# A change to a kernel

A Trainium2 kernel in raw Bass. Each change is traced through the code before it is run; then its result is given, and at the end why.

## The inputs

From the reference program:

~~~python
kernel_name = 'mk_lm_tower_d1_tok_ids768_r4_78b94b'
~~~

The reference program's inputs, by name, type and shape:

~~~text
x: int32 [16, 128]
mask_BS_i1_0: int32 [16, 128]
L0_tok_word_emb: float32 [50257, 192]
L0_tok_pos_emb: float32 [512, 192]
L0_tok_type_emb: float32 [2, 192]
L0_tok_ln_gamma: float32 [192]
L0_tok_ln_beta: float32 [192]
L0_attn_w_qkv: float32 [576, 192]
L0_attn_w_proj: float32 [192, 192]
L0_attn_b_proj: float32 [192]
L0_ffn_Wsc: float32 [192, 4]
L0_ffn_bsc: float32 [4]
L0_ffn_W1c: float32 [4, 192, 768]
L0_ffn_b1c: float32 [4, 768]
L0_ffn_W2c: float32 [4, 768, 192]
L0_ffn_b2c: float32 [4, 192]
L0_ffn_Wsu: float32 [192, 4]
L0_ffn_bsu: float32 [4]
L0_ffn_W1u: float32 [4, 192, 768]
L0_ffn_b1u: float32 [4, 768]
L0_ffn_W2u: float32 [4, 768, 192]
L0_ffn_b2u: float32 [4, 192]
~~~

## The kernel

This version passes the check below. Parts that the changes do not touch are left out, as marked.

~~~python
from contextlib import ExitStack
import concourse.bass as bass
from concourse import mybir
F32 = mybir.dt.float32
F16 = mybir.dt.float16
BF16 = mybir.dt.bfloat16
I32 = mybir.dt.int32
ALU = mybir.AluOpType
ACT = mybir.ActivationFunctionType
AX = mybir.AxisListType.X
ds = bass.ds
P = 128
SEQS = 16
NT = SEQS
N = NT * P
D = 192
D2 = D - P
DX = 2 * P
# ... lines 19 to 21 left out
CH = HEADS // RG
QC = CH * P
F = 768
FC = F // P
E = 4
CAP = N // E
LAG = 6
# ... lines 29 to 32 left out
XS = 2.0 ** 11
VS = 2.0 ** -3
UN = 1.0 / (XS * XS)
# ... lines 36 to 44 left out
def upto(engine, semaphore, count):
    if not isinstance(count, int) or count > 0:
        engine.wait_ge(semaphore, count)
def clip(count, most):
    return min(count, most) if isinstance(count, int) else count
def within(i, n):
    return not isinstance(i, int) or 0 <= i < n
def build(nc, ids, types, word, pos, type_emb, gamma, beta, wqkvp, b_proj,
          wr, wexp, b1, b2, xrows, out):
    with ExitStack() as ctx:
        def sb(name, shape, dt):
            return ctx.enter_context(nc.sbuf_tensor(name, shape, dt))
        def sem(name):
            return ctx.enter_context(nc.semaphore(name))
        ident = sb("ident", [P, P], F32)
        before = sb("before", [P, P], F16)
# ... lines 61 to 78 left out
        bproj_sb = sb("bproj_sb", [P, D], F32)
        wr_sb = sb("wr_sb", [P, 2, 2 * E], F32)
        b1_sb = sb("b1_sb", [P, 2 * E, FC], F32)
        b2_sb = sb("b2_sb", [P, 2 * E, D], F32)
        AC = 2 * QC + D + D
        w_hi = sb("w_hi", [P, AC], F16)
        w_lo = sb("w_lo", [P, AC], F16)
        w_mix = sb("w_mix", [P, AC], F16)
        w_tmp = sb("w_tmp", [P, AC], F16)
# ... lines 88 to 94 left out
        row_xs = sb("row_xs", [P, P], F16)
        bias_h = sb("bias_h", [P, 2, D], F16)
        bias_rows = sb("bias_rows", [P, D], F16)
        stats = sb("stats", [P, 3, 6], F32)
        mv = sb("mv", [P, 2, 3, 2], F32)
        vare = sb("vare", [P, 3], F32)
        rstd = sb("rstd", [P, 2, 3], F32)
        xn = sb("xn", [P, 2, DX], F32)
# ... lines 103 to 106 left out
        q_sb = sb("q_sb", [P, 2, QC], F32)
        k_sb = sb("k_sb", [P, 2, QC], F32)
        v_sb = sb("v_sb", [P, 2, HEADS, 2 * HD], F32)
        o_t = sb("o_t", [P, QC], F32)
# ... lines 111 to 121 left out
        x2t = sb("x2t", [P, 2, P], F32)
# ... lines 123 to 146 left out
        late = sb("late", [P, 3, NT, E], F32)
        dropped = sb("dropped", [P, NT], F32)
        ohx = sb("ohx", [P, NT + 1, E], F16)
        ends = sb("ends", [P, 3, 2 * E], F32)
        ge = sb("ge", [P, TC, E - 1], F32)
        tile_e = sb("tile_e", [P, TC], F32)
        pos2 = sb("pos2", [P, NT, E], F32)
        pos3 = sb("pos3", [P, NT, E], F32)
# ... lines 155 to 160 stand in the diff
        scale_c = scale[:, :].rearrange("p (i r) -> p i r", r=2)[:, :, 0]
        st = stage
        bias_f = st[:, 2 * AC:2 * AC + 2 * D].rearrange("p (a d) -> p a d", a=2)
        bias_m = st[:, 2 * AC + 2 * D:2 * AC + 4 * D].rearrange("p (a d) -> p a d", a=2)
        oh_s = st[:, 0:N // 2].bitcast(F16).rearrange("p (t s) -> p t s", t=NT)
        at0 = N // 2 + 3 * F
        oh_t = st[:, at0:at0 + NT * TC].rearrange("p (i t) -> p i t", i=NT)
        oh_m = st[:, at0 + NT * TC:at0 + 2 * NT * TC].bitcast(F16).rearrange("p (i a t) -> p i a t", i=NT, a=2)
# ... lines 169 to 175 left out
        act = st[:, N // 2:N // 2 + 2 * F].rearrange("p (a f) -> p a f", a=2)
        bank = ctx.enter_context(nc.psum_tensor("bank", [P, 8, 512], F32))
        V_BANK, X2_BANK, T_BANK, Q_BANK = 4, 5, 6, 7
        s_ids, s_emb, s_small, s_wqkv, s_biases, s_b2 = sem("s_ids"), sem("s_emb"), sem("s_small"), sem("s_wqkv"), sem("s_biases"), sem("s_b2")
        s_exp = [sem("s_exp0"), sem("s_exp1")]
        s_exp2 = sem("s_exp2")
        s_word = [sem(f"s_word{n}") for n in range(4)]
# ... lines 183 to 185 left out
        s_const, s_pconst, s_types, s_pt = sem("s_const"), sem("s_pconst"), sem("s_types"), sem("s_pt")
        s_bproj, s_add, s_e, s_zero = sem("s_bproj"), sem("s_add"), sem("s_e"), sem("s_zero")
        s_dconst = sem("s_dconst")
        s_whi, s_wsplit, s_ehi, s_esplit = sem("s_whi"), sem("s_wsplit"), sem("s_ehi"), sem("s_esplit")
        s_warm = sem("s_warm")
        s_st = [sem(f"s_st{n}") for n in range(3)]
        s_mv = [sem(f"s_mv{n}") for n in range(3)]
# ... lines 193 to 199 stand in the diff
        s_max = [sem(f"s_max{r}") for r in range(RG)]
        s_P = [sem(f"s_P{r}") for r in range(RG)]
        s_PT = [sem(f"s_PT{r}") for r in range(RG)]
        s_PTe = [sem(f"s_PTe{r}") for r in range(RG)]
        s_OT, s_OB = sem("s_OT"), sem("s_OB")
        s_O, s_rd, s_att = sem("s_O"), sem("s_rd"), sem("s_att")
        s_xn2 = sem("s_xn2")
        s_X2, s_x2t, s_lg = sem("s_X2"), sem("s_x2t"), sem("s_lg")
# ... lines 208 to 215 left out
        s_w1 = sem("s_w1")
        s_XT, s_xhi, s_xlo = sem("s_XT"), sem("s_xhi"), sem("s_xlo")
        s_H = [sem("s_H0"), sem("s_H1")]
        s_g = [sem("s_g0"), sem("s_g1")]
        s_Y, s_yb, s_y = sem("s_Y"), sem("s_yb"), sem("s_y")
        N_CONST = 11
        wide = lambda t: t.rearrange("p t d -> p (t d)")
# ... lines 223 to 229 stand in the diff
                experts[0:1, ds(first, n)], engines=[engine], min_val=0, max_val=2 * E - 1,
                skip_runtime_bounds_check_because="a count of E - 1 comparisons, plus 0 or E")[1]
            for m in range(n):
                found[first + m] = got[m]
        block = ctx.enter_context(nc.Block())
        @block.sync
        def _(sp):
            sp.dma_start(ids_sb[:, :], ids).then_inc(s_ids, 16)
# ... lines 238 to 248 stand in the diff
                upto(sp, s_esplit, 2 * (x - 1))
# ... lines 250 to 255 stand in the diff
                if at_step.get(i - 1, 0) in (1, 3):
                    load_first(at_step[i - 1] // 2 + 2)
                if within(i - 1, 4 * E) and i % 2 == 1:
                    load_second((i - 1) // 2)
                n = i - 3
                if within(n, NT):
                    sp.wait_ge(s_h2, n + 1)
                    upto(sp, s_out0, 16 * n)
                    sp.dma_start(out[ds(n * P, P), :], h2[:, n % 2, :]).then_inc(s_out0, 16)
                n = i - 4
                if within(n, NT):
                    sp.wait_ge(s_xn2, n + 1)
                    upto(sp, s_x, 32 * n)
                    sp.dma_start(xrows[ds(n * P, P), 0:D], xn2[:, n % 2, 0:D]).then_inc(s_x, 16)
                    sp.dma_start(xrows[ds(n * P, P), D:DX], xn2[:, n % 2, P:D]).then_inc(s_x, 16)
            each_step(body)
            sp.dma_start(wide(b2_sb[:, :, :]), b2.broadcast_to([P, 2 * E * D])).then_inc(s_b2, 16)
# ... lines 273 to 275 left out
        def _(pool):
# ... lines 277 to 286 left out
            pool.memset(low_rows[P // 2:P, :], XS).then_inc(s_const, 1)
            pool.wait_ge(s_const, 4)
            pool.iota(low_heads_i[:, :], pattern=[[0, 1]], base=0, channel_multiplier=1).then_inc(s_const, 1)
            def word_rows(n):
                pool.indirect_dma_start(
                    out=h[:, n, :], out_offset=None, in_=word,
                    in_offset=bass.IndirectOffsetOnAxis(ap=ids_sb[:, n:n + 1], axis=0)).then_inc(s_word[n % 4], 16)
            def embedding(n):
                pool.wait_ge(s_word[n % 4], 16 * (n // 4 + 1))
                pool.tensor_tensor(h[:, n, :], h[:, n, :], pos_sb[:, :], ALU.add).then_inc(s_add, 1)
            def roots(n):
                upto(pool, s_mv[0], clip(n + 1, NT))
                upto(pool, s_mv[1], clip(n, NT))
                upto(pool, s_mv[2], n - LAG + 1)
                pool.tensor_scalar(vare[:, :], mv[:, n % 2, :, 1], EPS, None, ALU.add).then_inc(s_ve, 1)
                upto(pool, s_h, clip(n - 1, NT))
                pool.wait_ge(s_ve, n + 1)
                pool.tensor_tensor(rstd[:, n % 2, :], vare[:, :], minus_half[:, :], ALU.pow).then_inc(s_rs, 1)
            def first_norm(n):
                pool.wait_ge(s_rs, n + 2)
                upto(pool, s_T, n - 1)
                at = (n + 1) % 2
                for lo, to in ((0, 0), (P, D)):
                    pool.tensor_scalar(xn[:, n % 2, to:to + D - lo], h[:, n, lo:], mv[:, at, 1, 0:1], rstd[:, at, 1:2],
                                       ALU.subtract, ALU.mult).then_inc(s_xn, 1)
            def second_norm(n):
                pool.wait_ge(s_rs, n + LAG + 1)
                upto(pool, s_X2, n - 1)
                upto(pool, s_x, 32 * (n - 1))
                at = (n + LAG) % 2
                pool.tensor_scalar(xn2[:, n % 2, 0:D], h2[:, n % 2, :], mv[:, at, 2, 0:1], rstd[:, at, 2:3],
                                   ALU.subtract, ALU.mult).then_inc(s_xn2, 1)
            pool.wait_ge(s_ids, 16)
# ... lines 320 to 333 stand in the diff
                    first_norm(i + 3)
                if 3 <= i + 7 < NT:
                    word_rows(i + 7)
                if within(i - 2, NT):
                    second_norm(i - 2)
                if within(i + 6, NT):
                    embedding(i + 6)
            each_step(body)
            pool.wait_ge(s_pperm_in, 1)
            pool.tensor_tensor(oh_m[:, :, 1, 0:TC], oh_t[:, :, 0:TC],
                               scale_c.unsqueeze(2).broadcast_to([P, NT, TC]), ALU.mult).then_inc(s_pperm, 1)
# ... lines 345 to 353 left out
            def scatter(o):
# ... lines 355 to 360 left out
                pool.indirect_dma_start(
                    out=out, out_offset=bass.IndirectOffsetOnAxis(ap=idx_out[:, o:o + 1], axis=0),
                    in_=y[:, o % YB, :], in_offset=None, bounds_check=N - 1, oob_is_err=False,
                    compute_op=ALU.add).then_inc(s_scatter[o % YB], 16)
# ... lines 365 to 374 left out
        def _(act_e):
            act_e.wait_ge(s_wqkv, 32)
            act_e.wait_ge(s_const, 5)
            act_e.activation(w_hi[:, :], st[:, 0:AC], ACT.Copy, scale=XS).then_inc(s_whi, 1)
            act_e.activation(w_tmp[:, :], st[:, AC:2 * AC], ACT.Copy, scale=low_rows[:, :]).then_inc(s_whi, 1)
# ... lines 380 to 382 left out
            def piece_hi(n):
                x = n // 2
                act_e.wait_ge(s_exp[x % 2], 16 * (x // 2 + 1))
                if n % 2 == 0:
                    act_e.activation(e_w[:, x, 0:F], w1_f[:, x % 2, 0:F], ACT.Copy, scale=XS).then_inc(s_ehi, 1)
# ... lines 388 to 391 left out
            def queries(n):
                if within(n, NT):
                    act_e.wait_ge(s_Q, n + 1)
                    act_e.activation(q_sb[:, n % 2, :], bank[:, Q_BANK, 0:QC], ACT.Copy,
# ... lines 396 to 404 left out
            def turned(n, r):
                if within(n, NT):
                    act_e.wait_ge(s_PT[r], n + 1)
                    upto(act_e, s_O, n)
                    act_e.activation(probs_t[:, r, :, :].rearrange("p c k -> p (c k)"),
                                     bank[:, r, 0:QC], ACT.Copy).then_inc(s_PTe[r], 1)
            def rows_hi(n):
                if within(n, NT + 3):
                    act_e.wait_ge(s_T, n + 1)
                    upto(act_e, s_VY, n)
                    lo, hi = (0 if within(n, NT) else DX), (2 * DX if within(n - 3, NT) else DX)
                    act_e.activation(t_hi[:, lo:hi], bank[:, T_BANK, lo:hi], ACT.Copy, scale=XS).then_inc(s_Thi, 1)
# ... lines 417 to 423 stand in the diff
                if within(n, NT):
                    act_e.wait_ge(s_O, n + 1)
                    upto(act_e, s_OB, n)
                    act_e.activation(o_t[:, :], bank[:, Q_BANK, 0:QC], ACT.Copy).then_inc(s_OT, 1)
            def halves_hi(i):
                if i in at_step:
                    piece_hi(at_step[i])
# ... lines 431 to 449 left out
            def expert_hi(t):
                act_e.wait_ge(s_XT, t + 1)
                upto(act_e, s_H[1], t - 1)
                act_e.activation(xg_hi[:, t % 2, :], bank[:, 4, 0:DX], ACT.Copy,
                                 scale=XS).then_inc(s_xhi, 1)
# ... lines 455 to 458 left out
            for t in range(TT):
# ... lines 460 to 468 left out
                for half in range(2):
                    act_e.wait_ge(s_H[half], t + 1)
                    for f in range(half * 3, half * 3 + 3):
                        ins = act_e.activation(
# ... lines 473 to 475 left out
                            scale=UN)
                    ins.then_inc(s_g[half], 1)
        @block.vector
        def _(dve):
            stt = dve.scalar_tensor_tensor
# ... lines 481 to 485 left out
            dve.tensor_scalar(low_heads[:, :], low_heads_i[:, :], UN * SCORE / HD, None, ALU.mult).then_inc(s_dconst, 1)
            dve.memset(mv[:, :, :, :].rearrange("p a m c -> p (a m c)"), 1.0).then_inc(s_zero, 1)
            for n in range(2):
                dve.memset(xn2[:, n, D:DX], 1.0).then_inc(s_zero, 1)
            dve.wait_ge(s_emb, 16 * 3)
            dve.tensor_tensor(pos_sb[:, :], pos_sb[:, :], ty[:, 0, :], ALU.add).then_inc(s_pt, 1)
            dve.tensor_tensor(ty[:, 1, :], ty[:, 1, :], ty[:, 0, :], ALU.subtract).then_inc(s_pt, 1)
            dve.tensor_copy(types_f[:, :], types_sb[:, :]).then_inc(s_types, 1)
# ... lines 494 to 510 stand in the diff
                dve.tensor_tensor(bias_f[:, 1, :], bias_f[:, 1, :], bias_h[:, 1, :], ALU.subtract).then_inc(s_bias, 1)
# ... lines 512 to 524 stand in the diff
                    dve.wait_ge(ready, n + 1)
                    dve.bn_stats(out=stats[:, m, :], in_=source).then_inc(s_st[m], 1)
            def bn_aggr(m, n, at, used, count):
                if within(n, NT):
                    upto(dve, used, count)
                    dve.wait_ge(s_st[m], n + 1)
                    dve.bn_aggr(out=mv[:, at, m, :], in_=stats[:, m, :]).then_inc(s_mv[m], 1)
            def piece_lo(n):
# ... lines 533 to 535 left out
                stt(out=e_w[:, x, F + n % 2 * F:2 * F + n % 2 * F], in0=w1_f[:, x % 2, n % 2 * F:(n % 2 + 1) * F],
                    scalar=XS, in1=high, op0=ALU.mult, op1=ALU.subtract).then_inc(s_esplit, 1)
            def maxima(n, r):
                if within(n, NT):
                    dve.wait_ge(s_S[r // 2], n + 1)
                    upto(dve, s_P[r], n)
                    dve.tensor_reduce(negmax[:, r, :], bank[:, r, 0:QC].rearrange("p (c k) -> p c k", c=CH),
                                      AX, ALU.max, negate=True).then_inc(s_max[r], 1)
            def type_rows(n):
                if within(n, NT):
                    dve.wait_ge(s_add, n + 1)
                    stt(out=h[:, n, :], in0=ty[:, 1, :], scalar=types_f[:, n:n + 1], in1=h[:, n, :], op0=ALU.mult,
                        op1=ALU.add).then_inc(s_e, 1)
            def scaled(n):
                if within(n, NT):
# ... lines 551 to 553 left out
                    stt(out=h[:, n, :], in0=h[:, n, :], scalar=mv[:, n % 2, 0, 0:1], in1=gamma_sb[:, :],
                        op0=ALU.subtract, op1=ALU.mult).then_inc(s_hg, 1)
            def embedded(n):
                if within(n, NT):
                    dve.wait_ge(s_rs, n + 1)
                    dve.wait_ge(s_hg, n + 1)
                    stt(out=h[:, n, :], in0=h[:, n, :], scalar=rstd[:, n % 2, 0:1], in1=beta_sb[:, :],
                        op0=ALU.mult, op1=ALU.add).then_inc(s_h, 1)
            def rows_lo(n):
                if within(n, NT + 3):
                    dve.wait_ge(s_Thi, n + 1)
                    lo, hi = (0 if within(n, NT) else DX), (2 * DX if within(n - 3, NT) else DX)
                    stt(out=t_lo[:, lo:hi], in0=bank[:, T_BANK, lo:hi], scalar=XS, in1=t_hi[:, lo:hi],
                        op0=ALU.mult, op1=ALU.subtract).then_inc(s_Tlo, 1)
            def keys_out(n):
                if within(n, NT):
                    dve.wait_ge(s_K, n + 1)
                    upto(dve, s_S[RG - 1], n - 1)
                    dve.tensor_scalar(k_sb[:, n % 2, :], bank[:, T_BANK, 0:QC], UN, None, ALU.mult).then_inc(s_k, 1)
            def values_out(n):
                if within(n, NT):
                    dve.wait_ge(s_VY, n + 1)
                    upto(dve, s_O, n - 1)
                    dve.tensor_scalar(v_sb[:, n % 2, :, 0:HD],
                                      bank[:, V_BANK, 0:D].rearrange("p (h e) -> p h e", h=HEADS),
                                      UN * VS, None, ALU.mult).then_inc(s_v, 1)
            def normalised(n):
                if within(n, NT):
                    dve.wait_ge(s_OB, n + 1)
                    o = bank[:, X2_BANK, 0:QC].rearrange("p (h e) -> p h e", h=HEADS)
# ... lines 584 to 586 left out
                    for h0, at in ((0, 0), (P // HD, D)):
                        g = HEADS - h0
                        dve.tensor_tensor(att[:, at:at + g * HD].rearrange("p (h e) -> p h e", h=g),
                                          o[:, h0:HEADS, 0:HD], rden[:, h0:HEADS, :].broadcast_to([P, g, HD]),
                                          ALU.mult).then_inc(s_att, 1)
            def residual(n):
                if within(n, NT):
                    dve.wait_ge(s_VY, n + 4)
                    upto(dve, s_out0, 16 * (n - 1))
                    upto(dve, s_xn2, n - 1)
                    stt(out=h2[:, n % 2, :], in0=bank[:, V_BANK, D:2 * D], scalar=UN / VS,
# ... lines 598 to 606 stand in the diff
            def maxima(n, r):
                if within(n, NT):
                    dve.wait_ge(s_S[r], n + 1)
                    upto(dve, s_P[r], n)
                    dve.tensor_reduce(negmax[:, r, :], bank[:, r, 0:QC].rearrange("p (c k) -> p c k", c=CH),
                                      AX, ALU.max, negate=True).then_inc(s_max[r], 1)
            def stats_of_e(n):
                bn_stats(0, h[:, n % NT, :], s_e, n)
            def stats_of_h(n):
# ... lines 616 to 625 stand in the diff
                normalised(i - 1)
                type_rows(i + 4)
                scaled(i + 3)
                halves_lo(i)
                embedded(i + 3)
                stats_of_e(i + 4)
                stats_of_h(i + 3)
                residual(i - 2)
# ... lines 634 to 647 stand in the diff
                for ins in written:
                    ins.then_inc(s_r, 1)
                count[0] += len(written)
                dve.wait_ge(s_r, count[0])
            by_router = logits[:, :, :].rearrange("p i (r e) -> p (i r) e", r=2)
            spread = lambda t, n: t.unsqueeze(2).broadcast_to([P, n, E])
            in_order = lambda t, n: t.unsqueeze(1).broadcast_to([P, n, E])
            common = pmax[:, :].rearrange("p (i r) -> p i r", r=2)[:, :, 0]
# ... lines 656 to 659 left out
            own(dve.memset(ohx[:, NT, :], 0.0),
                dve.memset(passed[:, 0, :, STEPS], 0.0),
                dve.memset(ends[:, :, 0:E], 0.0))
            dve.wait_ge(s_const, N_CONST)
            dve.wait_ge(s_lg, NT)
            own(dve.tensor_reduce(top[:, :], by_router, AX, ALU.max))
            dve.tensor_tensor(lg[:, :, :], by_router, spread(top[:, :], R2), ALU.subtract).then_inc(s_shifted, 1)
            dve.wait_ge(s_shifted, 1)
            own(stt(out=chosen[:, :, :], in0=lg[:, :, :], scalar=0.0, in1=in_order(ranked[:, :], R2),
                    op0=ALU.is_ge, op1=ALU.mult))
            own(dve.tensor_reduce(first[:, :], chosen[:, :, :], AX, ALU.max))
            dve.tensor_tensor(ohx[:, 0:NT, :], chosen_c, spread(first_c, NT), ALU.is_equal).then_inc(s_ohx, 1)
            own(dve.tensor_tensor(oh[:, :, :], chosen[:, :, :], spread(first[:, :], R2), ALU.is_equal))
            dve.wait_ge(s_ex, 1)
            own(dve.tensor_reduce(den[:, :], ex[:, :, :], AX, ALU.add),
                dve.tensor_reduce(ex_max[:, :], ex[:, :, :], AX, ALU.max))
            def probabilities_1():
# ... lines 677 to 684 stand in the diff
                own(stt(out=late[:, 0, :, :], in0=bank[:, 7, 0:NT * E].rearrange("p (i e) -> p i e", e=E),
                        scalar=float(CAP), in1=rkx[:, 0:NT, :], op0=ALU.is_ge, op1=ALU.mult),
                    dve.tensor_tensor(late[:, 1, :, :], under[:, :, :], oh_r[:, :, 0, :], ALU.mult))
                own(dve.tensor_tensor(late[:, 2, :, :], late[:, 0, :, :], late[:, 1, :, :], ALU.add))
                own(dve.tensor_reduce(dropped[:, :], late[:, 2, :, :], AX, ALU.add))
                dve.tensor_tensor(ohx[:, 0:NT, :], oh_r[:, :, 1, :], spread(dropped[:, :], NT),
                                  ALU.mult).then_inc(s_ohx, 1)
            def route_kept():
                dve.wait_ge(s_ohx, 2)
                own(dve.tensor_reduce(valid[:, :], ohx[:, 0:NT, :], AX, ALU.add))
                own(dve.tensor_tensor(tokv[:, :], token1[:, :], valid[:, :], ALU.mult),
                    dve.tensor_tensor(scv[:, :], scale_r[:, :, 1], valid[:, :], ALU.mult))
            pre = bank[:, 7, 0:NT * E].rearrange("p (i e) -> p i e", e=E)
            def route_ranks(u):
                dve.wait_ge(s_pre, u + 1)
                own(dve.tensor_tensor(pos3[:, :, :], pre, ohx[:, 0:NT, :], ALU.mult),
                    dve.tensor_tensor(held[:, :, :], bank[:, 7, NT * E:(NT + 1) * E].unsqueeze(2).broadcast_to([P, E, NT]),
                                      iota_r[:, :].unsqueeze(1).broadcast_to([P, E, NT]), ALU.is_gt))
                with nc.allow_low_precision(reason="sums of one whole number and zeros"):
                    own(dve.tensor_reduce(ends[:, 0, E:], held[:, :, :], AX, ALU.add),
                        dve.tensor_reduce(slot_i[:, 0, :], pos3[:, :, :], AX, ALU.add))
# ... lines 706 to 712 stand in the diff
                with nc.allow_low_precision(reason="sums of one whole number and zeros"):
                    own(dve.tensor_reduce(slot_i[:, 1, :], pos3[:, :, :], AX, ALU.add))
                own(dve.tensor_scalar(slot_hi[:, :], slot_i[:, 1, :], 7, None, ALU.logical_shift_right))
            def route_experts(u):
                n_t, t0 = (TC, 0) if u == 0 else (TU, TC)
                own(dve.tensor_tensor(ge[:, 0:n_t, :], iota_t[:, 0:n_t].unsqueeze(2).broadcast_to([P, n_t, E - 1]),
                                      ends[:, 2, E:2 * E - 1].unsqueeze(1).broadcast_to([P, n_t, E - 1]), ALU.is_ge))
                own(dve.tensor_reduce(tile_e[:, 0:n_t], ge[:, 0:n_t, :], AX, ALU.add))
                own(dve.tensor_scalar(experts[0:1, t0:t0 + n_t], tile_e[0:1, 0:n_t], float(E * u), None, ALU.add))
            def one_hot_hi(u):
                n_t = TC if u == 0 else TU
                ins = dve.tensor_tensor(oh_t[:, :, 0:n_t], slot_hi[:, :].unsqueeze(2).broadcast_to([P, NT, n_t]),
                                        iota_t[:, 0:n_t].unsqueeze(1).broadcast_to([P, NT, n_t]), ALU.is_equal)
                if u == 0:
                    ins.then_inc(s_pperm_in, 1)
                    dve.wait_ge(s_pperm_in, 1)
# ... lines 729 to 735 stand in the diff
                                         value.unsqueeze(2).broadcast_to([P, NT, n_t]), ALU.mult)
            def route_out(u):
                n_t, t0 = (TC, 0) if u == 0 else (TU, TC)
                dve.wait_ge(s_inv, u + 1)
                dve.tensor_scalar(idx_in[:, t0:t0 + n_t], bank[:, 7, 256:256 + n_t], -1.0, 0.0, ALU.add,
                                  ALU.max).then_inc(s_route, 1)
                own(dve.tensor_copy(inv[:, :, 0:n_t],
                                    bank[:, 7, 256:256 + 2 * n_t].rearrange("p (a t) -> p a t", a=2)))
                own(dve.tensor_scalar(empty[:, 0:n_t], inv[:, 0, 0:n_t], 0.0, float(2 * N), ALU.is_equal, ALU.mult),
                    dve.tensor_copy(slot_scale[:, t0:t0 + n_t], inv[:, 1, 0:n_t]))
                own(stt(out=out_f[:, 0:n_t], in0=inv[:, 0, 0:n_t], scalar=-1.0, in1=empty[:, 0:n_t],
                        op0=ALU.add, op1=ALU.add))
                dve.tensor_copy(idx_out[:, t0:t0 + n_t], out_f[:, 0:n_t]).then_inc(s_route_out, 1)
            probabilities_1()
            probabilities_2()
# ... lines 751 to 756 stand in the diff
            route_experts(0)
            route_out(0)
            def thresholds(level):
                now, old = level % 2, (level - 1) % 2
                if level > 0:
                    dve.wait_ge(s_cnt, level)
                    own(stt(out=passed[:, old, :, 0:STEPS],
                            in0=bank[:, 6, 0:E * STEPS].rearrange("p (e m) -> p e m", e=E), scalar=float(CAP),
                            in1=cand[:, old, :, :], op0=ALU.is_ge, op1=ALU.mult))
                    own(dve.tensor_reduce(passed[:, now, :, STEPS], passed[:, old, :, :], AX, ALU.max))
                if level < LEVELS:
                    own(stt(out=cand[:, now, :, :], in0=iota_m[:, :].unsqueeze(1).broadcast_to([P, E, STEPS]),
                            scalar=2.0 ** (-3 - 4 * level),
                            in1=passed[:, now, :, STEPS:].broadcast_to([P, E, STEPS]), op0=ALU.mult, op1=ALU.add))
                    dve.tensor_tensor(above[:, now, :, :].rearrange("p i (e m) -> p i e m", e=E),
                                      keys[:, :, :].unsqueeze(3).broadcast_to([P, NT, E, STEPS]),
                                      cand[:, now, :, :].unsqueeze(1).broadcast_to([P, NT, E, STEPS]),
                                      ALU.is_ge).then_inc(s_above, 1)
            def ranks_in():
                limit = passed[:, LEVELS % 2, :, STEPS].unsqueeze(1).broadcast_to([P, NT, E])
                own(dve.tensor_tensor(over[:, :, :], keys[:, :, :], limit, ALU.is_gt),
                    dve.tensor_tensor(same[:, :, :], keys[:, :, :], limit, ALU.is_equal),
                    dve.tensor_tensor(under[:, :, :], keys[:, :, :], limit, ALU.is_lt))
                own(dve.tensor_reduce(n_over[:, :], over[:, :, :].rearrange("p i e -> p e i"), AX, ALU.add))
                own(dve.tensor_copy(rkx[:, NT, :], n_over[:, :]))
                dve.tensor_tensor(rkx[:, 0:NT, :], same[:, :, :], oh_r[:, :, 0, :], ALU.mult).then_inc(s_rkx, 1)
# ... lines 783 to 785 left out
            def rows_lo(t):
                dve.wait_ge(s_xhi, t + 1)
                stt(out=xg_lo[:, t % 2, :], in0=bank[:, 4, 0:DX], scalar=XS,
                    in1=xg_hi[:, t % 2, :], op0=ALU.mult, op1=ALU.subtract).then_inc(s_xlo, 1)
            def rows_out(o):
# ... lines 791 to 794 left out
                dve.tensor_tensor(yb[:, :], bank[:, 5, 0:D], wide(b2_sb[:, ds(found[o], 1), :]), ALU.add).then_inc(s_yb, 1)
# ... lines 796 to 798 left out
                dve.tensor_scalar(y[:, o % YB, :], yb[:, :], slot_scale[:, o:o + 1], None, ALU.mult).then_inc(s_y, 1)
# ... lines 800 to 804 left out
            own(dve.tensor_tensor(keys[:, :, :], oh_r[:, :, 0, :], spread(common, NT), ALU.mult))
# ... lines 806 to 836 left out
        def _(pe):
            pe.wait_ge(s_const, 5)
            def transposed(b, at, rows):
                pe.transpose(bank[:, b, at:at + P], rows[:, 0:P], ident[:, :])
                return pe.transpose(bank[:, b, at + P:at + DX], rows[:, P:DX], ident[:, :])
            def five(out_ap, terms):
                for n, (lhs, rhs) in enumerate(terms):
                    ins = pe.matmul(out_ap, lhs, rhs, start=(n == 0), stop=(n == 4))
                return ins
            def parts(col, n):
                return w_hi[:, col:col + n], w_lo[:, col:col + n], w_mix[:, col:col + n]
# ... lines 848 to 865 left out
            def heads_of(base_col, b, done):
                for c in range(CH):
                    hi, lo, mix = parts(base_col + c * P, P)
                    ins = five(bank[:, b, c * P:(c + 1) * P],
                               ((hi, x0h), (lo, x0h), (hi, x0l), (mix, x1h), (mix, x1l)))
# ... lines 871 to 877 left out
            def embedded_t(n, first):
                if within(n, NT + 3):
                    if first:
                        upto(pe, s_k, clip(n, NT))
                        upto(pe, s_Tlo, n)
                    if within(n, NT):
                        pe.wait_ge(s_xn, 2 * n + 2)
                        ins = transposed(T_BANK, 0, xn[:, n % 2, :])
                        if not first or n < 3:
                            ins.then_inc(s_T, 1)
            def attended_t(n, first):
                if within(n, NT):
                    if first:
                        upto(pe, s_k, clip(n + 3, NT))
                        upto(pe, s_Tlo, n + 3)
                    pe.wait_ge(s_att, 2 * (n + 1))
                    ins = transposed(T_BANK, DX, att[:, :])
                    if not first or n + 3 >= NT:
                        ins.then_inc(s_T, 1)
# ... lines 897 to 903 stand in the diff
            def weighted(n):
                if within(n, NT):
                    for r in range(RG):
                        pe.wait_ge(s_PTe[r], n + 1)
                    pe.wait_ge(s_v, n + 2)
                    pe.wait_ge(s_q, clip(n + 2, NT))
                    upto(pe, s_OT, n)
# ... lines 911 to 916 left out
            def keys_of(n):
                if within(n, NT):
                    pe.wait_ge(s_Tlo, n + 1)
                    if n == 0:
                        pe.wait_ge(s_wsplit, 2)
                    heads_of(QC, T_BANK, s_K)
            def queries_of(n):
                if within(n, NT):
                    upto(pe, s_OT, n - 1)
                    heads_of(0, Q_BANK, s_Q)
            def turned_back(n):
# ... lines 928 to 941 stand in the diff
                                   ((x0h, hi), (x0h, lo), (x0l, hi), (x1h, mix), (x1l, mix)))
                    if within(m - 3, NT):
                        pe.wait_ge(s_Tlo, m + 1)
                        if m == 3:
                            pe.wait_ge(s_bias, 9)
                        hi, lo, mix = parts(2 * QC + D, D)
                        to = bank[:, V_BANK, D:2 * D]
                        pe.matmul(to, row_xs[:, :], bias_rows[:, :], start=True, stop=False)
# ... lines 950 to 973 stand in the diff
                keys_of(i + 1)
                turn(i, 0)
                turned_back(i - 1)
                queries_of(i + 1)
                turn(i, 1)
            each_step(body)
            def counts(of, done):
                at = bank[:, 7, 0:(NT + 1) * E]
                pe.matmul(at, before[:, :], of[:, :, :].rearrange("p i e -> p (i e)"), start=True, stop=False)
                for n in range(NT):
                    pe.matmul(bank[:, 7, (n + 1) * E:(NT + 1) * E], ones[:, :],
                              of[:, n:n + 1, :].broadcast_to([P, NT - n, E]), start=False, stop=False,
                              skip_group_check=True)
                ins = pe.matmul(at, ones[:, :], of[:, NT:, :].broadcast_to([P, NT + 1, E]), start=False, stop=True)
                ins.then_inc(done, 1)
            def invert(u):
# ... lines 990 to 993 left out
                at = bank[:, 7, 256:256 + 2 * n_t].rearrange("p (a t) -> p a t", a=2)
                for n in range(NT):
                    ins = pe.matmul(at, oh_s[:, n, :], oh_m[:, n, :, 0:n_t], start=(n == 0), stop=(n == NT - 1))
# ... lines 997 to 1011 left out
            for t in range(TT + 1):
# ... lines 1013 to 1032 left out
                if t < TT:
# ... lines 1034 to 1037 left out
                    for half in range(2):
                        upto(pe, s_g[half], t - 1)
                        for f in range(3 * half, 3 * half + 3):
                            hi, lo, mix = (w1[:, par, n * F + f * P:n * F + (f + 1) * P] for n in range(3))
                            ins = five(bank[:, 2 * par + half, (f % 3) * P:(f % 3 + 1) * P],
                                       ((hi, x0h), (lo, x0h), (hi, x0l), (mix, x1h), (mix, x1l)))
                        ins.then_inc(s_H[half], 1)
                if 0 <= t - 1:
# ... lines 1046 to 1048 left out
                    to = bank[:, 5, 0:D]
                    for c in range(FC):
                        ins = pe.matmul(to, act[:, 1 - par, c * P:(c + 1) * P],
# ... lines 1052 to 1054 left out
_ORDER = ["ids", "types", "word", "pos", "type_emb", "gamma", "beta", "wqkvp", "b_proj", "wr", "wexp", "b1", "b2"]
def kernel(**inputs):
# ... lines 1057 to 1069 left out
    laid["b_proj"] = a["L0_attn_b_proj"][None]
# ... lines 1071 to 1073 left out
    twice = [np.repeat(w[:, n * D:(n + 1) * D].reshape(D, HEADS, 1, HD), 2, axis=2).reshape(D, QC)
# ... lines 1075 to 1097 left out
~~~

## The check

Each version is built for the chip and then run in the instruction-level simulator with its race detector on. The run must end, and the outputs must be finite and agree with the reference within bounds. A version can fail by a data race, a semaphore race, a deadlock, NaN or inf, wrong values, a read of memory that it has not written, or a refusal by the build. The simulator fills memory that was never written with NaN and refuses most reads of bytes that still belong to an earlier tile.

## Change 1, to the kernel above

~~~diff
--- before.py
+++ after.py
@@ -155,6 +155,7 @@
         slot_i = sb("slot_i", [P, 2, NT], I32)
         slot_hi = sb("slot_hi", [P, NT], I32)
         slot_lo = sb("slot_lo", [P, NT], I32)
+        slot_lf = sb("slot_lf", [P, NT], F32)
         valid = sb("valid", [P, NT], F32)
         tokv = sb("tokv", [P, NT], F32)
         scv = sb("scv", [P, NT], F32)
@@ -193,7 +194,7 @@
         s_ve, s_rs = sem("s_ve"), sem("s_rs")
         s_hg, s_h, s_bias, s_xn = sem("s_hg"), sem("s_h"), sem("s_bias"), sem("s_xn")
         s_T, s_Thi, s_Tlo = sem("s_T"), sem("s_Thi"), sem("s_Tlo")
-        s_Q, s_K, s_VY, s_R = sem("s_Q"), sem("s_K"), sem("s_VY"), sem("s_R")
+        s_Q, s_K, s_VY = sem("s_Q"), sem("s_K"), sem("s_VY")
         s_q, s_k = sem("s_q"), sem("s_k")
         s_v, s_h2 = sem("s_v"), sem("s_h2")
         s_S = [sem(f"s_S{r}") for r in range(RG)]
@@ -223,7 +224,7 @@
         def each_step(body):
             for i in range(-9, NT + 9):
                 body(i)
-        at_step = {i: n for n, i in enumerate((-2, -1, 1, 3, 5, 7, 9, 11))}
+        at_step = {i: n for n, i in enumerate((1, 3, 5, 7, 9, 11, 13, 15))}
         at_tile = {i: 2 * E + n for n, i in enumerate((8, 11, 12, 13, 14, 15, 16, 17))}
         def lookup(engine, found, first, n):
             got = nc.values_load_multi_w_load_instructions(
@@ -238,11 +239,12 @@
             sp.dma_start(pos_sb[:, :], pos).then_inc(s_emb, 16)
             sp.dma_start(wide(ty[:, :, :]), type_emb.broadcast_to([P, 2 * D])).then_inc(s_emb, 16)
             sp.dma_start(types_sb[:, :], types).then_inc(s_emb, 16)
-            sp.dma_start(bproj_sb[:, :], b_proj.broadcast_to([P, D])).then_inc(s_bproj, 16)
             sp.dma_start(gamma_sb[:, :], gamma.broadcast_to([P, D])).then_inc(s_small, 16)
             sp.dma_start(beta_sb[:, :], beta.broadcast_to([P, D])).then_inc(s_small, 16)
+            sp.wait_ge(s_word[0], 16)
             sp.dma_start(st[:, 0:AC], wqkvp[0]).then_inc(s_wqkv, 16)
             sp.dma_start(st[:, AC:2 * AC], wqkvp[1]).then_inc(s_wqkv, 16)
+            sp.dma_start(bproj_sb[:, :], b_proj.broadcast_to([P, D])).then_inc(s_bproj, 16)
             sp.dma_start(wr_sb[:, :, :], wr).then_inc(s_biases, 16)
             sp.dma_start(b1_sb[:, :, :], b1).then_inc(s_biases, 16)
             def load_first(x):
@@ -250,6 +252,7 @@
                 sp.dma_start(w1_f[:, x % 2, :], wexp[:, x * WE:x * WE + 2 * F]).then_inc(s_exp[x % 2], 16)
             def load_second(x):
                 sp.dma_start(e_2[:, x, :], wexp[:, x * WE + 2 * F:(x + 1) * WE]).then_inc(s_exp2, 16)
+            sp.wait_ge(s_wqkv, 32)
             load_first(0)
             load_first(1)
             def body(i):
@@ -320,14 +323,28 @@
             word_rows(0)
             word_rows(1)
             word_rows(2)
+            pool.wait_ge(s_pt, 2)
+            pool.wait_ge(s_zero, 3)
+            embedding(0)
+            embedding(1)
+            roots(0)
+            embedding(2)
+            roots(1)
+            word_rows(3)
+            roots(2)
+            first_norm(1)
+            embedding(3)
+            word_rows(4)
+            word_rows(5)
+            embedding(4)
             for table, pattern, base, each in ((iota_s, [[1, P]], 0, 0), (iota_t, [[1, TC]], 0, 0),
                                                (token1, [[P, NT]], 1, 1), (iota_m, [[1, STEPS]], 1, 0),
                                                (ranked, [[-1, E]], E, 0), (iota_r, [[P, NT]], 0, 0)):
                 pool.iota(table[:, :], pattern=pattern, base=base, channel_multiplier=each,
                           allow_small_or_imprecise_dtypes=True).then_inc(s_const, 1)
-            pool.wait_ge(s_pt, 2)
-            pool.wait_ge(s_zero, 3)
             def body(i):
+                if i < -1:
+                    return
                 if within(i + 4, NT + LAG):
                     roots(i + 4)
                 if within(i + 3, NT):
@@ -417,7 +434,7 @@
             def second_rows(n):
                 if within(n, NT):
                     act_e.wait_ge(s_X2, n + 1)
-                    upto(act_e, s_R, n)
+                    upto(act_e, s_VY, n + 5)
                     act_e.activation(x2t[:, :, :].rearrange("p a t -> p (a t)"), bank[:, X2_BANK, 0:DX],
                                      ACT.Copy).then_inc(s_x2t, 1)
             def attended(n):
@@ -494,17 +511,24 @@
             dve.wait_ge(s_pt, 2)
             dve.wait_ge(s_types, 1)
             dve.wait_ge(s_zero, 3)
-            def projection_bias():
-                dve.wait_ge(s_bproj, 16)
-                dve.memset(row_xs[:, :], XS).then_inc(s_bias, 1)
-                dve.tensor_scalar(bias_f[:, 0, :], bproj_sb[:, :], VS / UN / XS, None, ALU.mult).then_inc(s_bias, 1)
-                dve.wait_ge(s_bias, 2)
-                dve.tensor_copy(bias_h[:, 0, :], bias_f[:, 0, :]).then_inc(s_bias, 1)
+            def projection_bias(part):
+                if part == 0:
+                    dve.wait_ge(s_bproj, 16)
+                    dve.memset(row_xs[:, :], XS).then_inc(s_bias, 1)
+                    dve.tensor_scalar(bias_f[:, 0, :], bproj_sb[:, :], VS / UN / XS, None, ALU.mult).then_inc(s_bias, 1)
+                    dve.wait_ge(s_bias, 2)
+                    dve.tensor_copy(bias_h[:, 0, :], bias_f[:, 0, :]).then_inc(s_bias, 1)
+                if part == 1:
+                    projection_bias_1()
+                if part == 2:
+                    projection_bias_2()
+            def projection_bias_1():
                 dve.wait_ge(s_bias, 3)
                 dve.tensor_tensor(bias_f[:, 1, :], bias_f[:, 0, :], bias_h[:, 0, :], ALU.subtract).then_inc(s_bias, 1)
                 dve.tensor_scalar(bias_m[:, 0, :], bias_h[:, 0, :], ident[:, 0:1], None, ALU.mult).then_inc(s_bias, 1)
                 dve.wait_ge(s_bias, 5)
                 dve.tensor_copy(bias_h[:, 1, :], bias_f[:, 1, :]).then_inc(s_bias, 1)
+            def projection_bias_2():
                 dve.wait_ge(s_bias, 6)
                 stt(out=bias_m[:, 1, :], in0=bias_h[:, 1, :], scalar=ident[:, 1:2], in1=bias_m[:, 0, :], op0=ALU.mult,
                     op1=ALU.add).then_inc(s_bias, 1)
@@ -512,13 +536,13 @@
                 dve.wait_ge(s_bias, 8)
                 stt(out=bias_rows[:, :], in0=bias_f[:, 1, :], scalar=ident[:, 2:3], in1=bias_m[:, 1, :], op0=ALU.mult,
                     op1=ALU.add).then_inc(s_bias, 1)
-            def split_lo():
+            def split_lo(a, b):
                 dve.wait_ge(s_whi, 1)
-                stt(out=w_lo[:, :], in0=st[:, 0:AC], scalar=XS, in1=w_hi[:, :], op0=ALU.mult,
+                stt(out=w_lo[:, a:b], in0=st[:, a:b], scalar=XS, in1=w_hi[:, a:b], op0=ALU.mult,
                     op1=ALU.subtract).then_inc(s_wsplit, 1)
-            def split_mix():
+            def split_mix(a, b):
                 dve.wait_ge(s_whi, 2)
-                stt(out=w_mix[:, :], in0=st[:, AC:2 * AC], scalar=XS, in1=w_tmp[:, :], op0=ALU.mult,
+                stt(out=w_mix[:, a:b], in0=st[:, AC + a:AC + b], scalar=XS, in1=w_tmp[:, a:b], op0=ALU.mult,
                     op1=ALU.subtract).then_inc(s_wsplit, 1)
             def bn_stats(m, source, ready, n):
                 if within(n, NT):
@@ -598,9 +622,9 @@
                         in1=h[:, n, :], op0=ALU.mult, op1=ALU.add).then_inc(s_h2, 1)
             def logits_out(n):
                 if within(n, NT):
-                    dve.wait_ge(s_R, n + 1)
+                    dve.wait_ge(s_VY, n + 6)
                     dve.tensor_copy(wide(logits[:, ds(n, 1), :]),
-                                    bank[:, X2_BANK, QC:QC + 2 * E]).then_inc(s_lg, 1)
+                                    bank[:, V_BANK, QC:QC + 2 * E]).then_inc(s_lg, 1)
             def halves_lo(i):
                 if i in at_step:
                     piece_lo(at_step[i])
@@ -616,10 +640,17 @@
                 bn_stats(1, h[:, n % NT, :], s_h, n)
             def stats_of_h2(n):
                 bn_stats(2, h2[:, n % 2, :], s_h2, n)
+            def first_rows():
+                dve.wait_ge(s_rs, 2)
+                for lo, to in ((0, 0), (P, D)):
+                    dve.tensor_scalar(xn[:, 0, to:to + D - lo], h[:, 0, lo:], mv[:, 1, 1, 0:1], rstd[:, 1, 1:2],
+                                      ALU.subtract, ALU.mult).then_inc(s_xn, 1)
             def body(i):
+                if i == -2:
+                    first_rows()
                 bn_aggr(2, i - 3, (i - 3 + LAG) % 2, s_xn2, i - 3 - 1)
+                maxima(i, 3)
                 logits_out(i - 5)
-                maxima(i, 3)
                 maxima(i, 2)
                 values_out(i)
                 keys_out(i + 1)
@@ -634,14 +665,17 @@
                 bn_aggr(1, i + 3, (i + 3 + 1) % 2, s_xn, 2 * (i + 3 - 1))
                 stats_of_h2(i - 2)
                 bn_aggr(0, i + 4, (i + 4) % 2, s_rs, i + 4 - 1)
+                if i == -2:
+                    split_lo(0, 2 * QC)
+                    split_mix(0, 2 * QC)
                 maxima(i + 1, 0)
                 rows_lo(i + 2)
                 maxima(i + 1, 1)
-                if i == -3:
-                    split_lo()
-                    split_mix()
-                if i == -1:
-                    projection_bias()
+                if i == -2:
+                    split_lo(2 * QC, AC)
+                    split_mix(2 * QC, AC)
+                if i in (-1, 0, 1):
+                    projection_bias(i + 1)
             each_step(body)
             count = [1]
             def own(*written):
@@ -677,8 +711,9 @@
                 own(dve.reciprocal(rec[:, :], den[:, :]))
             def probabilities_2():
                 own(dve.tensor_tensor(pmax[:, :], ex_max[:, :], rec[:, :], ALU.mult))
+            def probabilities_3():
                 own(dve.reciprocal(pm_rec[:, :], pmax[:, :]))
-            def probabilities_3():
+            def probabilities_4():
                 own(dve.tensor_tensor(scale[:, :], pmax[:, :], pm_rec[:, :], ALU.mult))
             def route_in():
                 dve.wait_ge(s_rank, 1)
@@ -706,7 +741,8 @@
                 own(dve.tensor_tensor(ends[:, 1, E:], ends[:, 0, E:], ends[:, 0, E - 1:2 * E - 1], ALU.add),
                     dve.tensor_scalar(slot_lo[:, :], slot_i[:, 0, :], P - 1, None, ALU.bitwise_and))
             def route_tiles(u):
-                own(dve.tensor_tensor(ends[:, 2, E:], ends[:, 1, E:], ends[:, 1, E - 2:2 * E - 2], ALU.add))
+                own(dve.tensor_tensor(ends[:, 2, E:], ends[:, 1, E:], ends[:, 1, E - 2:2 * E - 2], ALU.add),
+                    dve.tensor_copy(slot_lf[:, :], slot_lo[:, :]))
                 own(stt(out=pos2[:, :, :], in0=in_order(ends[:, 2, E - 1:2 * E - 1], NT),
                         scalar=float(P), in1=pre, op0=ALU.mult, op1=ALU.add))
                 own(dve.tensor_tensor(pos3[:, :, :], pos2[:, :, :], ohx[:, 0:NT, :], ALU.mult))
@@ -729,7 +765,7 @@
                 else:
                     own(ins)
             def one_hot_lo():
-                return dve.tensor_tensor(oh_s[:, :, :], slot_lo[:, :].unsqueeze(2).broadcast_to([P, NT, P]),
+                return dve.tensor_tensor(oh_s[:, :, :], slot_lf[:, :].unsqueeze(2).broadcast_to([P, NT, P]),
                                          iota_s[:, :].unsqueeze(1).broadcast_to([P, NT, P]), ALU.is_equal)
             def one_hot_of(a, value, n_t):
                 return dve.tensor_tensor(oh_m[:, :, a, 0:n_t], oh_t[:, :, 0:n_t],
@@ -751,6 +787,7 @@
             route_ranks(0)
             route_tiles(0)
             probabilities_3()
+            probabilities_4()
             one_hot_hi(0)
             one_hot_of(0, token1[:, :], TC)
             one_hot_lo().then_inc(s_perm, 1)
@@ -897,7 +934,7 @@
             def second_t(n):
                 if within(n, NT):
                     pe.wait_ge(s_xn2, n + 1)
-                    upto(pe, s_lg, n)
+                    upto(pe, s_x2t, n)
                     pe.wait_ge(s_att, 2 * clip(n + 3, NT))
                     ins = transposed(X2_BANK, 0, xn2[:, n % 2, :])
                     ins.then_inc(s_X2, 1)
@@ -928,14 +965,16 @@
                 if within(n, NT):
                     pe.wait_ge(s_OT, n + 1)
                     upto(pe, s_x2t, n - 2)
-                    upto(pe, s_lg, n - 3)
                     for c in range(CH):
                         ins = pe.transpose(bank[:, X2_BANK, c * P:(c + 1) * P], o_t[:, c * P:(c + 1) * P], ident[:, :])
                     ins.then_inc(s_OB, 1)
             def values_of(m):
-                if within(m, NT + 3):
+                if within(m, NT + 5):
                     upto(pe, s_v, clip(m, NT) + 1)
                     upto(pe, s_h2, clip(m - 3, NT))
+                    upto(pe, s_lg, m - 5)
+                    if m == 0:
+                        pe.wait_ge(s_wsplit, 4)
                     if within(m, NT):
                         hi, lo, mix = parts(2 * QC, D)
                         ins = five(bank[:, V_BANK, 0:D],
@@ -950,24 +989,20 @@
                         for lhs, rhs in ((a0h, hi), (a0h, lo), (a0l, hi), (a1h, mix)):
                             pe.matmul(to, lhs, rhs, start=False, stop=False)
                         ins = pe.matmul(to, a1l, mix, start=False, stop=True)
+                    if within(m - 5, NT):
+                        if m == 5:
+                            pe.wait_ge(s_biases, 16 * 3)
+                        pe.wait_ge(s_x2t, m - 4)
+                        at = bank[:, V_BANK, QC:QC + 2 * E]
+                        pe.matmul(at, x2t[:, 0, :], wr_sb[:, 0, :], start=True, stop=False)
+                        ins = pe.matmul(at, x2t[:, 1, :], wr_sb[:, 1, :], start=False, stop=True)
                     ins.then_inc(s_VY, 1)
-            def router(n):
-                if within(n, NT):
-                    if n == 0:
-                        pe.wait_ge(s_biases, 16 * 2)
-                    pe.wait_ge(s_x2t, n + 1)
-                    upto(pe, s_lg, n)
-                    pe.wait_ge(s_att, 2 * clip(n + 4, NT))
-                    at = bank[:, X2_BANK, QC:QC + 2 * E]
-                    pe.matmul(at, x2t[:, 0, :], wr_sb[:, 0, :], start=True, stop=False)
-                    pe.matmul(at, x2t[:, 1, :], wr_sb[:, 1, :], start=False, stop=True).then_inc(s_R, 1)
             def body(i):
                 turn(i - 1, 3)
                 turn(i - 1, 2)
                 values_of(i)
                 embedded_t(i + 1, True)
                 attended_t(i - 2, False)
-                router(i - 5)
                 scores(i)
                 second_t(i - 4)
                 weighted(i - 1)
~~~

### Trace

1. The hunks in order.
   - SBUF: new `slot_lf` [P, NT] F32.
   - Semaphores: `s_R` is dropped.
   - `at_step` moves to 1..15.
   - SP: it waits `s_word[0]` before the `wqkvp` loads, and `s_wqkv` before `load_first`. The `bproj_sb` load moves later.
   - Pool: a hand-written prologue precedes the iotas. `body` returns for i < -1.
   - ACT: `second_rows` waits `s_VY, n + 5` where it waited `s_R, n`.
   - DVE: `projection_bias` becomes three parts, `split_lo`/`split_mix` go by column range, and `logits_out` reads `V_BANK`. New `first_rows` writes `xn[:, 0]`. `maxima(i, 3)` moves ahead of `logits_out`.
   - DVE routing: reciprocal work is split over one more function, and `one_hot_lo` reads `slot_lf`.
   - PE: `second_t` waits `s_x2t`, `turned_back` loses its `s_lg` wait, and `router` is folded into `values_of`, with new waits on `s_lg`, `s_wsplit` 4, `s_biases` 48 and `s_x2t`.

2. `slot_lf`: `dve.tensor_copy(slot_lf[:, :], slot_lo[:, :])` runs inside `own(...)` in `route_tiles`. `slot_lo` came from an earlier `own`, whose wait on `s_r` precedes. The closing `own` wait precedes `one_hot_lo`. Written before read; 64 bytes per partition.

3. SP prologue. `sp.wait_ge(s_word[0], 16)` needs `word_rows(0)`, which Pool issues after `s_ids` 16, and the ids load is the first SP DMA. The three `s_emb` loads precede the wait too. `word_rows(4)` also increments `s_word[0]`, but only after `embedding(0)` has waited for 16. `s_wqkv` 32 is met by the two loads just above its wait. No cycle here.

4. Pool prologue against DVE. `embedding(0)` feeds `type_rows(0)` at DVE i=-4, then `stats_of_e(0)` and `bn_aggr(0, 0)`, giving `s_mv[0]`=1 for `roots(0)`. `roots(1)` needs `s_mv[0]`≥2 and `s_mv[1]`≥1, both produced at i=-3 after `embedded(0)`, which needs `s_rs`≥1. `roots(2)` needs `s_mv[1]`≥2, produced at DVE i=-2. `first_rows` opens i=-2 and needs `s_rs`≥2, which `roots(1)` gives. `type_rows(2)` at i=-2 needs `s_add` 3, met by `embedding(2)` before `roots(1)`. The chain moves.

5. Could PE's wait `s_xn` ≥ 2 for n=0 be met by Pool's `first_norm(1)` instead of `first_rows`? `first_norm(1)` waits `s_rs` 3, so it needs `roots(2)`, which needs `s_mv[1]`=2 from `bn_aggr(1, 1)`. That DVE instruction stands after `first_rows` on the same queue, and the Trainium skill's PSUM page states that VectorE's queue is strict FIFO. The Pool increments therefore come third and fourth. The slot also agrees: n=0 uses at=(0+1)%2=1, as `first_rows` writes it. Pool never calls `first_norm(0)` now, and `body(-1)` begins at `first_norm(2)`, so each row is normalised once.

6. Weight splits. At i=-2 the first pair writes columns 0..2·QC and takes `s_wsplit` to 2, which `keys_of(0)` waits for. The second pair takes it to 4, which `values_of(0)` waits for. `heads_of(0, ...)` and `heads_of(QC, ...)` stay below 2·QC. `queries_of(0)` follows `keys_of(0)` on PE. The three `projection_bias` parts at i=-1, 0, 1 keep the increments 3, 6, 9; `m == 3` waits 9. Covered.

7. Bank use by the router. Its output moves to `bank[:, V_BANK, QC:QC + 2 * E]`. Is the read by `logits_out` apart from the next PE writes to that bank? `logits_out(n)` waits `s_VY` n+6, the increment of `values_of(n+5)`, and `values_of(n+6)` waits `s_lg` n+1. `values_out` is guarded by `s_v` and `residual` by `s_h2`. The last trip m=20 has n=15, within `NT + 5`, and `logits_out(15)` is at i=20. In X2_BANK, `second_t(n)` waits `s_x2t` n. These orders hold.

8. `x2t` reuse. `second_rows(n)` waits `s_VY` n+5. Router n-1 sits in `values_of(n+4)`, whose increment is the (n+5)th. For n=0 it waits for 5, given by `values_of(0..4)`, which do not need `x2t`. `values_of(5)` then waits `s_x2t` ≥ 1. No cycle through these two.

9. The new bias wait in `values_of(5)`: `pe.wait_ge(s_biases, 16 * 3)`. Which increments reach it? The SP lines are `sp.dma_start(wr_sb[:, :, :], wr).then_inc(s_biases, 16)` and `sp.dma_start(b1_sb[:, :, :], b1).then_inc(s_biases, 16)`, a total of 32. The b2 load is `.then_inc(s_b2, 16)`, and `b_proj` is `.then_inc(s_bproj, 16)`. The diff adds no increment of `s_biases`.

10. Could an unprinted line add the third 16? The small inputs are all accounted for: ids on `s_ids`; pos, type_emb and types on `s_emb`; gamma and beta on `s_small`; wqkvp on `s_wqkv`; wexp on `s_exp*`. The removed router waited `16 * 2`, exactly wr plus b1. A third independent increment would have let that older wait pass with wr unlanded, which the check counts as a fault. The printed total is therefore 32.

11. Effect: at i=5 PE reaches `values_of(5)`. `within(0, NT)` holds and m == 5, so PE waits for 48 with the semaphore at 32. The sixth `s_VY` never comes. DVE stops at `values_out(5)`, whose wait is `s_VY` 6, or earlier for PE's later work. ACT and Pool then stop behind them. SP's row loop stops on `s_h2`, so even its tail is out of reach.

12. Weighing. The reordered prologue, the shared `s_xn` and the moved router bank all close on their waits. The `s_biases` count falls short on every schedule: 48 wanted, 32 supplied. The residual doubt is only an unprinted increment. The forecast is a run that stops with PE stuck at `values_of(5)`.

Verdict before the run: it deadlocks (chance of passing: 5 in 100).

### Result

The version deadlocked.

~~~text
DeadlockException: Deadlock detected!
simulate(): machine quiescent with 5 timeline(s) still parked — deadlock:
  Core 0: PE is stuck at I-5795 (EventSemaphore, just before kernel.py:997): s_biases (Sem104) is 32 and must be >= 48. Everything found on this core that adds to it has run; SP I-63 (DMACopy, kernel.py:249) is the last in program order.
  Core 0: PL is stuck at I-351 (EventSemaphore, just before kernel.py:304): s_mv0 (Sem141) is 8 and must be >= 9. DVE I-3619 (BNStatsAggregate, kernel.py:555) would add 1, but comes 6 instructions after I-3610, where DVE is stuck; 7 more instructions would add to it.
  Core 0: SP is stuck at I-81 (EventSemaphore, just before kernel.py:267): s_h2 (Sem159) is 2 and must be >= 3. DVE I-3611 (TensorScalarPtr, kernel.py:621) would add 1, but comes 1 instruction after I-3610, where DVE is stuck; 13 more instructions would add to it.
  Core 0: ACT is stuck at I-1057 (EventSemaphore, just before kernel.py:433): s_T (Sem150) is 6 and must be >= 7. PE I-5805 (Matmult, kernel.py:878) would add 1, but comes 7 instructions after I-5795, where PE is stuck; 12 more instructions would add to it.
  Core 0: DVE is stuck at I-3610 (EventSemaphore, just before kernel.py:621): s_VY (Sem155) is 5 and must be >= 6. PE I-5797 (Matmult, kernel.py:998) would add 1, but comes 2 instructions after I-5795, where PE is stuck; 15 more instructions would add to it.
~~~

## Trying a fix

Step 9 found it: PE's wait before kernel.py:997 wants `s_biases` at 48, and the message reads 32 with every adder run, the last at kernel.py:249. The repair restores `16 * 2`, covering `wr` and `b1`; `b2` has its own `s_b2`, and `values_of` does not read it.

~~~diff
--- before.py
+++ after.py
@@ -992,5 +992,5 @@
                     if within(m - 5, NT):
                         if m == 5:
-                            pe.wait_ge(s_biases, 16 * 3)
+                            pe.wait_ge(s_biases, 16 * 2)
                         pe.wait_ge(s_x2t, m - 4)
                         at = bank[:, V_BANK, QC:QC + 2 * E]
~~~

The two loads on `s_biases` raise it to exactly 32, so the wait is met only once both have landed and `wr_sb` is safe to read. `values_of(5)` then gives the sixth `s_VY`, which frees DVE. The risk is a second fault hidden behind the stop: the router's new place in `V_BANK`, the last trips through m = 20, or the routing through `slot_lf`. The printed waits on `s_lg`, `s_x2t` and `s_VY` appear to close, so a pass is likely. Chance of passing: 89 in 100.

The patched version passed the check.

The pass confirms that two loads of 16 meet the wait, and that no second fault stopped the run behind it; the patched version was not run on a chip. The patch cures the fault: PE still waits for both loads before it reads `wr_sb`. It adds no other order and keeps the router in `values_of`. The prologue, the weight splits and the bank move passed together, so no hunk is proven alone.

## Why change 1 failed

The rule comes from the code: a `wait_ge` can be met only if the increments to its semaphore can total its value. Before the change, the removed `router` waited for `16 * 2`, the full total of the two loads, so it was both reachable and enough to show landed data, as the Trainium skill's DMA page states of a full count.

A chip would hang too, since no engine there supplies the missing 16; the skill's page on hangs names an unsatisfiable semaphore wait as a cause.

The trace in hindsight. The forecast was right, and steps 9 to 11 decided it. Step 10 rested partly on left-out lines, arguing that no unprinted increment exists; the message settles that.

Step 11 has DVE stop at `values_out(5)`, or earlier for PE's later work; the stop is earlier, but for the same sixth `s_VY`. The message puts I-3610 just before the instruction that would make `s_h2` 3, which is `residual(2)` at i=4, whose wait `n + 4` is also `s_VY` 6.

To carry over. When a change moves, adds or renumbers a wait on a semaphore, add up every increment to that semaphore that can come before the wait is met, and compare the total with the waited value.
